# A change to a kernel

A Trainium2 kernel in raw Bass. Each change is traced through the code before it is run; then its result is given, and at the end why.

## The inputs

From the reference program:

~~~python
kernel_name = 'mk_conv_preact_d4_conv_nchw16_29c659'
~~~

The reference program's inputs, by name, type and shape:

~~~text
x: float32 [1, 16, 2048, 2048]
L0_conv_weights: float32 [15, 16, 16]
L0_conv_bias: float32 [15]
L1_conv_weights: float32 [15, 16, 16]
L1_conv_bias: float32 [15]
L2_conv_weights: float32 [15, 16, 16]
L2_conv_bias: float32 [15]
L3_conv_weights: float32 [15, 16, 16]
L3_conv_bias: float32 [15]
~~~

## The kernel

This version passes the check below. Parts that the changes do not touch are left out, as marked.

~~~python
import itertools
from contextlib import ExitStack
import numpy as np
import concourse.bass as bass
from concourse import mybir
LAYERS = 4
CH = 16
BLK = 128
PAIR = 2 * CH
SUB = 4
RANGE = 64
WROWS = 2
WIDE = PAIR * WROWS
COLS = BLK // WIDE
CHUNKS = RANGE // WROWS
REGIONS = CHUNKS // COLS
BANK_REGIONS = 4
MARKS = 2
DATA = PAIR * SUB
EIGHT = 2 * DATA + MARKS * COLS
VW = RANGE // SUB // 2 * EIGHT
QUAD = 4
HALF_AT = 16
BY_STRIP = 2
V_SLOTS = 2 * QUAD
ROWS = 6 * CH
FEATS = 5 * CH
EPS = 1e-5
U_, V_, E_, B_, P_, Q_ = (slice(CH * k, CH * k + CH) for k in range(6))
(D_DIA, D_GAM, D_TRACE, D_RHO, D_TOTAL, R_DIA, SWAP, R_GAM, SAME, S_DIA, S_GAM, ALL_TRACE, R_RHO, S_RHO,
 ALL_TOTAL) = range(15)
def quads(n):
    nb = n // BLK
# ... lines 34 to 43 left out
        count = [len(plain[r]) for r in ranges]
        def left(xyz):
            x, y, z = xyz
            return (count[0] - x - y, count[1] - 3 + x, count[2] - z, count[3] - 6 + z + y)
# ... lines 48 to 52 left out
        for special, (r, use), (s, other) in ((tri[0], (2 * J, x), (2 * J + 1, 3 - x)),
                                              (rect, (2 * J, y), (2 * K + 1, 3 - y)),
                                              (tri[1], (2 * K, z), (2 * K + 1, 3 - z))):
# ... lines 56 to 65 left out
def pair_tiles(n):
    return [tile for group in quads(n)[0] for tile in group]
def quad_ranges(n):
    return [list(dict.fromkeys(piece[2] for tile in group for piece in tile)) for group in quads(n)[0]]
# ... lines 70 to 81 left out
    row = np.arange(RANGE)[:, None]
# ... lines 83 to 85 left out
        for lo, hi, r, J, half in tile:
# ... lines 87 to 99 left out
        for at, g, j, width in strip:
# ... lines 101 to 104 left out
def as_units(z):
    count, _, n = z.shape
    twos = z[:count - 1].reshape(count // 2, 2, BLK, n).transpose(0, 2, 1, 3)
    return np.ascontiguousarray(twos).reshape(count // 2, BLK, 2 * n), np.ascontiguousarray(z[count - 1, :, 0:n // 2])
def put_back(twos_out, half_out, diag_out, n):
    count = len(strips(n))
    o = np.zeros((count, BLK, n), np.float32)
    o[:count - 1] = twos_out.reshape(count // 2, BLK, 2, n).transpose(0, 2, 1, 3).reshape(count - 1, BLK, n)
    o[count - 1, :, 0:n // 2] = half_out
    o = o.reshape(count, SUB, 2, CH, n)
    upper = np.zeros((CH, n, n), np.float32)
    lower = np.zeros((CH, n, n), np.float32)
    for q, strip in enumerate(strips(n)):
        for at, g, j, width in strip:
            upper[:, SUB * g:SUB * g + SUB, j:j + width] = o[q, :, 0, :, at:at + width].transpose(1, 0, 2)
            lower[:, SUB * g:SUB * g + SUB, j:j + width] = o[q, :, 1, :, at:at + width].transpose(1, 0, 2)
    i = np.arange(n)
    res = np.where((i[:, None] > i[None])[None], lower.transpose(0, 2, 1), upper)
    res[:, i, i] = diag_out.transpose(1, 0, 2).reshape(CH, n)
    return res[None]
def constants(n):
    eye = np.eye
    part = np.arange(BLK)
    sub_of, half, chan_of = part // PAIR, part // CH % 2, part % CH
# ... lines 129 to 147 left out
    one = np.ones(BLK)
    pieces = {
        "ident": eye(BLK),
        "sub": (sub_of[:, None] == np.arange(SUB)).astype(np.float64),
        "v_sub": (v_sub[:, None] == np.arange(SUB)).astype(np.float64),
        "v_own": (part[:, None] % WROWS == np.arange(WROWS)).astype(np.float64),
        "pair": ((v_half * CH + v_chan)[:, None] == np.arange(PAIR)) / n,
# ... lines 155 to 172 left out
    where, at = {}, 0
# ... lines 174 to 176 left out
        where[name] = (v.shape[0], at, v.shape[1])
        at += v.shape[1]
    return blob, where
def build(nc, n, v, twos, half, dia, dia_pair, weights, biases, const_f32, twos_out, half_out, out_dia, where):
    F32 = mybir.dt.float32
    ALU, ACT, AX = mybir.AluOpType, mybir.ActivationFunctionType, mybir.AxisListType
    nb = n // BLK
    sums = n // 2 // PAIR
# ... lines 185 to 187 left out
    spans = quad_ranges(n)
    _, late_block, late_quads = quads(n)
# ... lines 190 to 194 left out
    BANK = min(512, n)
# ... lines 196 to 198 left out
    with ctx:
        def sb(name, shape, dt=F32):
            return ctx.enter_context(nc.sbuf_tensor(name, shape, dt))
        def sem(name):
            return ctx.enter_context(nc.semaphore(name))
        Z_OWN = 15
# ... lines 205 to 209 left out
        after = min(V_SLOTS * VW // n, 8) // 2
        TWOS = own_twos + after
# ... lines 212 to 219 left out
        def stores_of(d):
            return 3 if d == 0 else 2 if d < BY_STRIP else 1
        def stored(d, turn):
            return 16 * (turn if d >= BY_STRIP else turn - 1 + stores_of(d))
        def strip_buf(u, k):
            return home(u)[0] if units[u] == (half_strip,) else home(u)[0][:, k * n:(k + 1) * n]
        const = sb("const", [BLK, const_f32.shape[1]])
# ... lines 227 to 238 left out
        gram_own = sb("gram_own", [BLK, PAIR])
        dia_in = sb("dia_in", [BLK, nb, CH])
        dia_cov = sb("dia_cov", [FEATS, FEATS])
        bias_sb = sb("bias_sb", [1, LAYERS, 15])
        beta = sb("beta", [1, LAYERS])
        step_m = sb("step_m", [97, LAYERS, ROWS])
        step_mean = sb("step_mean", [97, LAYERS, ROWS])
        state = sb("state", [ROWS, FEATS + 1])
# ... lines 247 to 255 left out
        col = sb("col", [ROWS, 8])
# ... lines 257 to 260 left out
        k_all = rs[0:1, :, :].rearrange("p r f -> p (r f)")[:, 0:BLK]
        k_col = sb("k_col", [BLK, 1])
        ones = col_sum[0:1, :, :].rearrange("p b c -> p (b c)")
        wsize = LAYERS * 6 * ROWS
        place_size = 2 * wsize + 4 * LAYERS * CH
        early_size = place_size + LAYERS * 15 * CH + 2 * nb * FEATS + LAYERS * ROWS
        early_slots = -(-(early_size + sums * PAIR) // n)
        early_use = ring_own[:, Z_OWN - early_slots:, :].rearrange("p s w -> p (s w)")
        part_sum = ring_own[:, Z_OWN - 1, n // 2:n // 2 + sums * PAIR].rearrange("p (s c) -> p s c", c=PAIR)
        place_buf = early_use[0:CH, 0:place_size]
        at = place_size + LAYERS * 15 * CH
        wt = early_use[0:CH, place_size:at].rearrange("p (l k o) -> p l k o", l=LAYERS, k=15)
        dia2 = early_use[:, at:at + nb * FEATS].rearrange("p (b f) -> p b f", f=FEATS)
        dia2s = early_use[:, at + nb * FEATS:at + 2 * nb * FEATS].rearrange("p (b f) -> p b f", f=FEATS)
        brow = early_use[0:1, at + 2 * nb * FEATS:early_size].rearrange("p (l r) -> p l r", l=LAYERS)
        place = [place_buf[:, m * wsize:(m + 1) * wsize].rearrange("p (l r o) -> p l r o", l=LAYERS, r=6)
                 for m in range(2)]
        wtmp = place_buf[:, 2 * wsize:place_size].rearrange("p (k l o) -> p k l o", k=4, l=LAYERS)
        ps = ctx.enter_context(nc.psum_tensor("ps", [BLK, 8, 512], F32))
        def regions(q):
            half = ps[:, q % 2 * 4:q % 2 * 4 + 4, 0:BANK_REGIONS * (WIDE + MARKS)]
            return half.rearrange("p b (m w) -> p b m w", m=BANK_REGIONS)
        late = slice(late_block * per_block, (late_block + 1) * per_block)
        dia_acc = ps[0:FEATS, 0, 512 - FEATS:512]
        def c(name):
            rows, at, width = where[name]
            return const[0:rows, at:at + width]
# ... lines 288 to 294 left out
        def pairs_of(s):
            got = vbuf[:, s]
            return bass.AP(got.tensor, got.offset, [list(got.ap[0]), [SUB, PAIR], [EIGHT, RANGE // SUB // 2],
                                                    [DATA + MARKS * COLS, 2], [1, SUB]])
# ... lines 299 to 301 left out
        const_in, dia_loaded, weights_in = sem("const_in"), sem("dia_loaded"), sem("weights_in")
        dia_scaled, dia_multiplied, dia_cov_done = sem("dia_scaled"), sem("dia_multiplied"), sem("dia_cov_done")
        gram_done, summed, sum_added = sem("gram_done"), sem("summed"), sem("sum_added")
        gram_staged, gram_added, rows_added = sem("gram_staged"), sem("gram_added"), sem("rows_added")
        spread_early, spread_late = sem("spread_early"), sem("spread_late")
        rs_done, ones_done = sem("rs_done"), sem("ones_done")
        place_done, matrices_in, beta_done = sem("place_done"), sem("matrices_in"), sem("beta_done")
        pool_own, dve_own = sem("pool_own"), sem("dve_own")
        to_pe, from_pe = sem("to_pe"), sem("from_pe")
        f2_ready, f2_done, root_in, root_out = sem("f2_ready"), sem("f2_done"), sem("root_in"), sem("root_out")
# ... lines 312 to 317 left out
        def _(sp):
            def load(d):
                sp.dma_start(two_buf[d % TWOS], twos[d]).then_inc(z_in[d % TWOS], 16)
            for layer in range(LAYERS):
                sp.dma_start(wt[:, layer], weights[layer].rearrange("k c o -> c k o")).then_inc(weights_in, 16)
                sp.dma_start(bias_sb[:, layer], biases[layer].rearrange("(z k) -> z k", z=1)).then_inc(weights_in, 16)
            for t in range(0, len(tiles), 2):
                s = t % V_SLOTS
                if t >= V_SLOTS:
                    sp.wait_ge(gram_done, t - V_SLOTS + 2)
                    sp.wait_ge(summed, t - V_SLOTS + 2)
                sp.dma_start(early[:, s * VW:(s + 2) * VW], v[t // 2]).then_inc(v_in[s // 2], 16)
                if t == V_SLOTS - 2:
                    sp.dma_start(const[:, :], const_f32).then_inc(const_in, 16)
                    sp.dma_start(dia2[:, :, :], dia_pair).then_inc(dia_loaded, 16)
                    sp.dma_start(dia_in[:, :, :], dia).then_inc(dia_loaded, 16)
            sp.wait_ge(matrices_in, 16 * 13)
            sp.wait_ge(dia_cov_done, 1)
            for d in range(own_twos - 1):
                load(d)
            sp.dma_start(half_buf, half).then_inc(z_in[TWOS], 16)
            sp.wait_ge(gram_done, len(tiles))
            sp.wait_ge(summed, len(tiles))
            for d in range(own_twos, TWOS):
                load(d)
            sp.wait_ge(from_pe, 1)
            load(own_twos - 1)
            for d in range(TWOS, half_strip // 2):
                sp.wait_ge(z_out[d % TWOS], stored(d % TWOS, d // TWOS))
                load(d)
            for s in range(TWOS):
                sp.wait_ge(z_out[s], stored(s, len(range(s, half_strip // 2, TWOS))))
            sp.wait_ge(z_out[TWOS], 16)
            sp.wait_ge(dia_out, 16 * 4)
        @block.gpsimd
        def _(pool):
            own = [0]
            def link(ins):
                own[0] += 1
                ins.then_inc(pool_own, 1)
                pool.wait_ge(pool_own, own[0])
            def add_quad(q):
                got = stage[:, q % 2].rearrange("p (m e) w -> p m e w", e=2)
                total = gram_all[:, :, 0:WIDE].rearrange("p (m e) w -> p m e w", e=2)
                pool.wait_ge(gram_staged, q + 1)
                if q:
                    pool.wait_ge(rows_added, q)
                for k, r in enumerate(spans[q]):
                    rows = row_sum[:, r * REGIONS:(r + 1) * REGIONS].rearrange("p (m e) -> p m e", e=2)
                    for e in range(2):
                        last = nc.gpsimd.tensor_tensor(rows[:, :, e], rows[:, :, e],
                                                       got[:, :, e, k if e else WIDE + k], ALU.add)
                last.then_inc(rows_added, 1)
                if q == len(spans) - 1:
                    pool.wait_ge(rows_added, len(spans))
                    pool.wait_ge(matrices_in, 16 * 13)
                    nc.gpsimd.tensor_tensor(spread[:, late], row_sum[:, late].unsqueeze(2).to_broadcast([BLK, per_block, SUB]),
                                            c("v_sub").unsqueeze(1).to_broadcast([BLK, per_block, SUB]),
                                            ALU.mult).then_inc(spread_late, 1)
                if q:
                    pool.wait_ge(gram_added, q)
                for e in range(2):
                    at = MARKS if e else 0
                    last = nc.gpsimd.tensor_tensor(total[:, :, e], total[:, :, e], got[:, :, e, at:at + WIDE], ALU.add)
                last.then_inc(gram_added, 1)
            link(nc.gpsimd.memset(gram_all[:, :, :], 0.0))
            link(nc.gpsimd.memset(col_sum[:, :, :], 0.0))
            link(nc.gpsimd.memset(row_sum[:, :], 0.0))
            pool.wait_ge(weights_in, 16 * 2 * LAYERS)
            coefs, mean_coefs = place
            def w(k):
                return wt[:, :, k, :]
            def put(dst, a, b, op=ALU.add):
                link(nc.gpsimd.tensor_tensor(dst, a, b, op))
            def neg(dst, a):
                link(nc.gpsimd.tensor_scalar(dst, a, -1.0, None, ALU.mult))
            link(nc.gpsimd.memset(coefs, 0.0))
            link(nc.gpsimd.memset(mean_coefs, 0.0))
            UR, VR, ER, BR, PR, QR = range(6)
            for rb, (r, s_, d, on_u, on_v) in ((UR, (R_RHO, S_RHO, D_RHO, SAME, SWAP)),
                                               (VR, (R_GAM, S_GAM, D_GAM, SWAP, SAME))):
                put(coefs[:, :, rb, U_], w(r), w(on_u))
                put(coefs[:, :, rb, V_], w(s_), w(on_v))
                put(coefs[:, :, rb, B_], w(r), w(s_))
                put(coefs[:, :, rb, E_], coefs[:, :, rb, B_], w(d))
            tr, ts, td, tk = (wtmp[:, k] for k in range(4))
            for tmp, a, b in ((tr, R_RHO, R_GAM), (ts, S_RHO, S_GAM), (td, D_RHO, D_GAM)):
                put(tmp, w(a), w(b))
            link(nc.gpsimd.tensor_scalar(wtmp[:, 0:3], wtmp[:, 0:3], 1.0 / n, None, ALU.mult))
            link(nc.gpsimd.tensor_scalar(tk, w(ALL_TOTAL), 1.0 / n, None, ALU.mult))
            eb = coefs[:, :, ER]
            bb = coefs[:, :, BR]
            put(eb[:, :, U_], w(R_DIA), tr)
            put(eb[:, :, V_], w(S_DIA), ts)
            put(eb[:, :, B_], eb[:, :, U_], eb[:, :, V_])
            put(eb[:, :, E_], eb[:, :, B_], w(D_DIA))
            put(eb[:, :, E_], eb[:, :, E_], td)
            put(coefs[:, :, PR, P_], w(SAME), w(SWAP))
            put(coefs[:, :, QR, Q_], w(SAME), w(SWAP), ALU.subtract)
            both = coefs[:, :, PR, P_]
            put(eb[:, :, E_], eb[:, :, E_], both)
            neg(bb[:, :, U_], tr)
            neg(bb[:, :, V_], ts)
            put(bb[:, :, E_], bb[:, :, U_], bb[:, :, V_])
            put(bb[:, :, B_], bb[:, :, E_], both)
            put(bb[:, :, E_], bb[:, :, E_], td, ALU.subtract)
            link(nc.gpsimd.tensor_copy(mean_coefs, coefs))
            mb = mean_coefs
            def more(rb, cols, a, op=ALU.add):
                put(mb[:, :, rb, cols], mb[:, :, rb, cols], a, op)
            for rb, r, s_ in ((UR, R_RHO, S_RHO), (VR, R_GAM, S_GAM), (ER, R_DIA, S_DIA)):
                more(rb, U_, w(s_))
                more(rb, V_, w(r))
            for cols in (U_, V_, E_, B_):
                more(UR, cols, w(ALL_TOTAL))
                more(ER, cols, w(ALL_TRACE))
                more(ER, cols, tk)
                more(BR, cols, tk, ALU.subtract)
            more(UR, E_, w(D_TOTAL))
            more(ER, E_, w(D_TRACE))
            more(ER, U_, ts)
            more(ER, V_, tr)
            more(BR, U_, ts, ALU.subtract)
            more(BR, V_, tr, ALU.subtract)
            link(nc.gpsimd.tensor_scalar(td, w(D_TOTAL), 1.0 / n, None, ALU.mult))
            more(ER, E_, td)
            own[0] += 1
            nc.gpsimd.tensor_tensor(mb[:, :, BR, E_], mb[:, :, BR, E_], td, ALU.subtract).then_inc(pool_own, 1)
            pool.wait_ge(pool_own, own[0])
            nc.gpsimd.memset(col[:, 7:8], 0.0).then_inc(place_done, 1)
            for t, tile in enumerate(tiles):
                pool.wait_ge(summed, t + 1)
                if t:
                    pool.wait_ge(sum_added, t)
                blocks = list(dict.fromkeys(piece[3] for piece in tile))
                for J in blocks:
                    lo = min(piece[0] for piece in tile if piece[3] == J)
                    hi = max(piece[1] for piece in tile if piece[3] == J)
                    last = nc.gpsimd.tensor_tensor(col_sum[lo:hi, J], col_sum[lo:hi, J], part_sum[lo:hi, t % sums], ALU.add)
                last.then_inc(sum_added, 1)
                if t % QUAD == 1 and t > QUAD:
                    add_quad(t // QUAD - 1)
            add_quad(len(spans) - 1)
            pool.wait_ge(gram_added, len(spans))
            left = REGIONS // 2
            while left:
# ... lines 464 to 469 left out
            nc.gpsimd.tensor_tensor(rs[:, 0, 3 * CH:4 * CH], gram_own[:, 0:CH], gram_own[:, CH:], ALU.add)
            nc.gpsimd.tensor_tensor(rs[:, 1, 4 * CH:], gram_own[:, 0:CH], gram_own[:, CH:], ALU.subtract).then_inc(rs_done, 1)
            pool.wait_ge(to_pe, 1)
            nc.gpsimd.memset(ones, 1.0).then_inc(ones_done, 1)
        @block.scalar
        def _(act):
            for q in range(len(spans)):
                act.wait_ge(gram_done, QUAD * (q + 1))
                if q >= 2:
                    act.wait_ge(gram_added, q - 1)
                nc.scalar.activation(stage[:, q % 2].rearrange("p (b m) w -> p b m w", m=BANK_REGIONS),
                                     regions(q), ACT.Copy).then_inc(gram_staged, 1)
                if q == 1:
                    act.wait_ge(dia_multiplied, 1)
                    nc.scalar.activation(dia_cov[:, :], dia_acc, ACT.Copy).then_inc(dia_cov_done, 1)
                if q == 5:
                    act.wait_ge(place_done, 1)
                if 5 <= q < 17:
                    m, rb = divmod(q - 5, 6)
                    dst = (step_m, step_mean)[m]
                    act.dma_start(dst[rb * CH:(rb + 1) * CH], place[m][:, :, rb, :]).then_inc(matrices_in, 16)
                if q == 17:
                    act.wait_ge(beta_done, 1)
                    act.dma_start(step_mean[96:97], brow[:, :, :]).then_inc(matrices_in, 16)
                if q == max(len(spans) - 2, 17):
                    act.wait_ge(matrices_in, 16 * 13)
                    act.wait_ge(rows_added, len(spans) - late_quads)
                    for a in range(SUB):
                        for first, end in [p for p in ((0, late.start), (late.stop, groups)) if p[0] < p[1]]:
# ... lines 499 to 501 left out
            def root(layer):
                act.wait_ge(root_in, layer + 1)
                nc.scalar.activation(col[:, 4:5], col[:, 3:4], ACT.Sqrt).then_inc(root_out, 1)
# ... lines 505 to 534 left out
        def _(dve):
            own = [0]
            def link(ins):
                own[0] += 1
                ins.then_inc(dve_own, 1)
                dve.wait_ge(dve_own, own[0])
            tt = nc.vector.tensor_tensor
            for t in range(len(tiles)):
                s = t % V_SLOTS
                dve.wait_ge(v_in[s // 2], 16 * (t // V_SLOTS + 1))
                if t >= sums:
                    dve.wait_ge(sum_added, t - sums + 1)
                nc.vector.tensor_reduce(
                    part_sum[:, t % sums],
                    pairs_of(s), AX.XYZ, ALU.add).then_inc(summed, 1)
                if t == 4:
                    dve.wait_ge(const_in, 16)
                    dve.wait_ge(dia_loaded, 32)
                    tt(dia2s[:, :, :], dia2[:, :, :], c("dia_scale").unsqueeze(1).to_broadcast([BLK, nb, FEATS]),
                       ALU.mult).then_inc(dia_scaled, 1)
                    nc.vector.tensor_copy(f1[:, :, 2 * CH:3 * CH], dia_in[:, :, :])
                    nc.vector.tensor_reduce(feat_sum[:, 2 * CH:], dia_in[:, :, :].rearrange("p b c -> p c b"), AX.X, ALU.add)
                    nc.vector.tensor_copy(state[:, 0:FEATS], c("state"))
                    link(nc.vector.tensor_copy(state_t[:, :], c("state_t")))
                if t == 8:
                    dve.wait_ge(weights_in, 16 * 2 * LAYERS)
                    link(nc.vector.tensor_reduce(beta[:, :], bias_sb[:, :, :], AX.X, ALU.add))
                    link(nc.vector.memset(brow[:, :, :], 0.0))
                    nc.vector.tensor_copy(brow[:, :, 0:4 * CH],
                                          beta[:, :].unsqueeze(2).to_broadcast([1, LAYERS, 4 * CH])).then_inc(beta_done, 1)
                    link(nc.vector.memset(rs[:, :, :], 0.0))
                    link(nc.vector.memset(normed[:, :], 0.0))
                    nc.vector.memset(normed[96:97, FEATS:FEATS + 1], 1.0)
                    nc.vector.memset(m80[:, :, :], 0.0)
                    link(nc.vector.memset(mean_row[:, :], 0.0))
                if t == 12:
                    dve.wait_ge(dia_cov_done, 1)
                    link(tt(dia_cov[:, :], dia_cov[:, :], c("blocks"), ALU.mult))
            dve.wait_ge(matrices_in, 16 * 13)
            dve.wait_ge(sum_added, len(tiles))
            dve.wait_ge(from_pe, 1)
            by_row = ps[:, 0, 0:nb * PAIR].rearrange("p (b c) -> p b c", c=PAIR)
            nc.vector.scalar_tensor_tensor(f1[:, :, 0:CH], col_sum[:, :, CH:], 1.0 / n, by_row[:, :, 0:CH],
# ... lines 578 to 678 left out
        def _(pe):
            mm = nc.tensor.matmul
            def quad(parity, turn):
                for slot in range(QUAD * parity, QUAD * parity + QUAD):
                    opens, closes = slot % QUAD == 0, slot % QUAD == QUAD - 1
                    if slot % 2 == 0:
                        pe.wait_ge(v_in[slot // 2], 16 * (turn + 1))
                    for k in range(CHUNKS):
                        m, lane = k // COLS, k % COLS * WIDE
                        last = mm(regions(parity)[lane:lane + WIDE, m // BANK_REGIONS, m % BANK_REGIONS],
                                  chunk(slot, k, False), chunk(slot, k, True),
                                  start=opens and m % BANK_REGIONS == 0,
                                  stop=closes and m % BANK_REGIONS == BANK_REGIONS - 1)
                    last.then_inc(gram_done, 1)
            quad(0, 0)
            quad(1, 0)
            pe.wait_ge(gram_staged, 1)
            pe.wait_ge(dia_scaled, 1)
            for b in range(nb):
                last = mm(dia_acc, dia2s[:, b], dia2[:, b], start=b == 0, stop=b == nb - 1)
            last.then_inc(dia_multiplied, 1)
            pe.wait_ge(dia_cov_done, 1)
            with pe.Fori(1, len(spans) // 2) as turn:
                pe.wait_ge(gram_staged, 2 * turn - 1)
                quad(0, turn)
                pe.wait_ge(gram_staged, 2 * turn)
                quad(1, turn)
            moving = const[:, 0:256].bitcast(mybir.dt.bfloat16)
            def spin(count, bank):
                for _ in range(count):
                    mm(ps[:, bank, 0:512], moving[:, 0:BLK], moving, start=True, stop=True)
            def by_rows(b):
                for h in range(2):
                    first = b * per_block + h * per_block // 2
                    last = mm(ps[64 * h:64 * h + 64, 0, b * PAIR:(b + 1) * PAIR],
                              spread[:, first:first + per_block // 2].rearrange("p g a -> p (g a)"),
                              c("pair"), start=True, stop=True)
                return last
            one = ident[0:1, 0:1]
            pe.wait_ge(gram_staged, len(spans) - 1)
            pe.wait_ge(spread_early, 1)
            for b in range(nb):
                if b != late_block:
                    by_rows(b)
            spin(3, 1)
            pe.wait_ge(spread_late, 1)
            by_rows(late_block).then_inc(from_pe, 1)
            spin(6, 1)
            pe.wait_ge(to_pe, 1)
            mm(ps[:, 2, 0:3 * CH], c("mean"), feat_sum[:, :], start=True, stop=True).then_inc(from_pe, 1)
            spin(9, 1)
            pe.wait_ge(to_pe, 2)
            cov = ps[0:FEATS, 3, 0:FEATS]
            for b in range(nb):
                mm(cov, f1[:, b], f1[:, b], start=b == 0, stop=False)
            pe.wait_ge(to_pe, 3)
            mm(ps[0:ROWS, 0, 0:1], mean_row[:, :], one, start=True, stop=True)
            mm(ps[0:FEATS, 0, 1:2], m80[:, 0], one, start=True, stop=True)
            mm(cov, m80[:, 1], m80[:, 0], start=False, stop=False)
            pe.wait_ge(rs_done, 1)
            mm(cov, c("gram_p"), rs[:, 0], start=False, stop=False)
            mm(cov, c("gram_q"), rs[:, 1], start=False, stop=True).then_inc(from_pe, 1)
            spin(3, 1)
            pe_in = 4
            for layer in range(LAYERS):
                if layer > 1:
                    spin(3, 7)
                pe.wait_ge(to_pe, pe_in)
                mm(ps[0:ROWS, 0, 0:1], c("centre"), state[:, FEATS:], start=True, stop=True)
                mm(ps[0:ROWS, 1, 0:FEATS], state_t[:, :], phi[:, :], start=True, stop=True).then_inc(from_pe, 1)
                if layer == 1:
                    pe.wait_ge(f2_done, 1)
                if layer:
                    spin(3, 7)
                pe.wait_ge(to_pe, pe_in + 1)
                mm(ps[0:ROWS, 2, 0:1], c("energy"), col[:, 2:3], start=True, stop=False)
                mm(ps[0:ROWS, 2, 0:1], c("energy_mean"), col[:, 1:2], start=False, stop=True).then_inc(from_pe, 1)
                if layer:
                    spin(9, 7)
                else:
                    pe.wait_ge(gram_staged, len(spans))
                    for b in range(nb):
                        last = nc.tensor.transpose(ps[0:FEATS, 4 + b * BLK // BANK, b * BLK % BANK:b * BLK % BANK + BLK],
                                                   f1[:, b], ident)
# ... lines 763 to 767 left out
                mm(ps[0:FEATS, 0, 256:256 + ROWS], normed[0:ROWS, 0:FEATS], step_m[0:ROWS, layer],
                   start=True, stop=True).then_inc(from_pe, 1)
                pe_in += 3
            spin(3, 7)
            pe.wait_ge(to_pe, pe_in)
            mm(ps[0:1, 2, 0:CH], m_col[:, :], state_t[:, P_], start=True, stop=True)
            mm(ps[:, 0, 0:CH], c("spread_p"), state_t[:, P_], start=True, stop=False)
# ... lines 775 to 815 left out
def kernel(x, **inputs):
# ... lines 817 to 820 left out
    def dram(name, a):
        arrays[name] = a
        aps[name] = nc.dram_tensor(name, a.shape, mybir.dt.from_np(a.dtype), kind="ExternalInput").ap()
        return aps[name]
    x = np.asarray(x)
    n = x.shape[2]
    nb = n // BLK
    blob, where = constants(n)
    pairs, twos_in, half_in = lay_out(x)
    on_diagonal = x[0][:, np.arange(n), np.arange(n)].reshape(CH, nb, BLK).transpose(2, 1, 0)
    twice = np.zeros((BLK, nb, FEATS), np.float32)
    twice[:, :, 3 * CH:4 * CH] = on_diagonal
    twice[:, :, 4 * CH:] = on_diagonal
    v = dram("pairs", pairs)
    twos = dram("strip_in", twos_in)
    half = dram("half_in", half_in)
    dia = dram("dia", np.ascontiguousarray(on_diagonal))
    dia_pair = dram("dia_pair", twice)
    ws = [dram(f"weights{k}", np.ascontiguousarray(inputs[f"L{k}_conv_weights"])) for k in range(LAYERS)]
    bs = [dram(f"bias{k}", np.ascontiguousarray(inputs[f"L{k}_conv_bias"])) for k in range(LAYERS)]
    cf = dram("const_f32", blob)
    twos_out = nc.dram_tensor("out", twos_in.shape, mybir.dt.float32, kind="ExternalOutput").ap()
    half_out = nc.dram_tensor("half_out", half_in.shape, mybir.dt.float32, kind="ExternalOutput").ap()
    out_dia = nc.dram_tensor("out_dia", (4, CH, n // 4), mybir.dt.float32, kind="ExternalOutput").ap()
    build(nc, n, v, twos, half, dia, dia_pair, ws, bs, cf, twos_out, half_out, out_dia, where)
    r = run_bass_kernel_spmd(nc, [arrays], core_ids=[0])
    return put_back(*(np.asarray(r.results[0][k]) for k in ("out", "half_out", "out_dia")), n)
~~~

## The check

Each version is built for the chip and then run in the instruction-level simulator with its race detector on. The run must end, and the outputs must be finite and agree with the reference within bounds. A version can fail by a data race, a semaphore race, a deadlock, NaN or inf, wrong values, a read of memory that it has not written, or a refusal by the build. The simulator fills memory that was never written with NaN and refuses most reads of bytes that still belong to an earlier tile. The race detector takes semaphore waits and drains, with what follows from them, as order. Queue order serves between TensorE's matmuls and transposes, except in the row-tile case below; on another engine it does not order a compute instruction's write after an earlier compute instruction's read, whatever the distance. It also counts as data races, when nothing orders them, two engines on one PSUM bank and 32-partition quadrant, reads included; two matmuls from different row tiles of one tiling mode into one bank and quadrant; and two Pool instructions in which different Q7 cores both read or both write the same 16 partitions, the cores being counted from each operand's start partition. A wait on an engine's compute instruction covers its earlier compute instructions. Most reads of SBUF or PSUM bytes last written under another tensor's name are refused, padding included.

## Change 1, to the kernel above

~~~diff
--- before.py
+++ after.py
@@ -20,6 +20,8 @@
 EIGHT = 2 * DATA + MARKS * COLS
 VW = RANGE // SUB // 2 * EIGHT
 QUAD = 4
+DIA_TURN = 3
+PLACE_FROM = 8
 HALF_AT = 16
 BY_STRIP = 2
 V_SLOTS = 2 * QUAD
@@ -122,6 +124,50 @@
     res = np.where((i[:, None] > i[None])[None], lower.transpose(0, 2, 1), upper)
     res[:, i, i] = diag_out.transpose(1, 0, 2).reshape(CH, n)
     return res[None]
+def matrix_terms(n):
+    U, V, E, B, P, Q = range(6)
+    step = np.zeros((6, 6, 15))
+    for row, rho, s, d, on_u, on_v in ((U, R_RHO, S_RHO, D_RHO, SAME, SWAP), (V, R_GAM, S_GAM, D_GAM, SWAP, SAME)):
+        step[row, U, [rho, on_u]] += 1
+        step[row, V, [s, on_v]] += 1
+        step[row, B, [rho, s]] += 1
+        step[row, E, [rho, s, d]] += 1
+    step[E, U, [R_RHO, R_GAM]] += 1 / n
+    step[E, V, [S_RHO, S_GAM]] += 1 / n
+    step[E, U, R_DIA] += 1
+    step[E, V, S_DIA] += 1
+    step[E, B] += step[E, U] + step[E, V]
+    step[E, E] += step[E, B]
+    step[E, E, [D_RHO, D_GAM]] += 1 / n
+    step[E, E, [D_DIA, SAME, SWAP]] += 1
+    step[B, U, [R_RHO, R_GAM]] -= 1 / n
+    step[B, V, [S_RHO, S_GAM]] -= 1 / n
+    step[B, B] += step[B, U] + step[B, V]
+    step[B, E] += step[B, B]
+    step[B, E, [D_RHO, D_GAM]] -= 1 / n
+    step[B, B, [SAME, SWAP]] += 1
+    step[P, P, [SAME, SWAP]] += 1
+    step[Q, Q, SAME] += 1
+    step[Q, Q, SWAP] -= 1
+    more = np.zeros((6, 6, 15))
+    for row, rho, s in ((U, R_RHO, S_RHO), (V, R_GAM, S_GAM), (E, R_DIA, S_DIA)):
+        more[row, U, s] += 1
+        more[row, V, rho] += 1
+    for o in (U, V, E, B):
+        more[U, o, ALL_TOTAL] += 1
+        more[E, o, ALL_TRACE] += 1
+        more[E, o, ALL_TOTAL] += 1 / n
+        more[B, o, ALL_TOTAL] -= 1 / n
+    more[U, E, D_TOTAL] += 1
+    more[E, E, D_TRACE] += 1
+    more[E, E, D_TOTAL] += 1 / n
+    more[B, E, D_TOTAL] -= 1 / n
+    for row, by in ((E, 1 / n), (B, -1 / n)):
+        more[row, U, [S_RHO, S_GAM]] += by
+        more[row, V, [R_RHO, R_GAM]] += by
+    def listed(a):
+        return [(o, k, a[:, o, k]) for o in range(6) for k in range(15) if a[:, o, k].any()]
+    return listed(step), listed(more)
 def constants(n):
     eye = np.eye
     part = np.arange(BLK)
@@ -148,6 +194,7 @@
     one = np.ones(BLK)
     pieces = {
         "ident": eye(BLK),
+        "terms": np.repeat(np.array([by for part in matrix_terms(n) for _, _, by in part]).T, CH, axis=0),
         "sub": (sub_of[:, None] == np.arange(SUB)).astype(np.float64),
         "v_sub": (v_sub[:, None] == np.arange(SUB)).astype(np.float64),
         "v_own": (part[:, None] % WROWS == np.arange(WROWS)).astype(np.float64),
@@ -177,7 +224,7 @@
         where[name] = (v.shape[0], at, v.shape[1])
         at += v.shape[1]
     return blob, where
-def build(nc, n, v, twos, half, dia, dia_pair, weights, biases, const_f32, twos_out, half_out, out_dia, where):
+def build(nc, n, v, twos, half, dia, weights, biases, const_f32, twos_out, half_out, out_dia, where):
     F32 = mybir.dt.float32
     ALU, ACT, AX = mybir.AluOpType, mybir.ActivationFunctionType, mybir.AxisListType
     nb = n // BLK
@@ -239,8 +286,8 @@
         gram_own = sb("gram_own", [BLK, PAIR])
         dia_in = sb("dia_in", [BLK, nb, CH])
         dia_cov = sb("dia_cov", [FEATS, FEATS])
-        bias_sb = sb("bias_sb", [1, LAYERS, 15])
-        beta = sb("beta", [1, LAYERS])
+        bias_sb = sb("bias_sb", [97, LAYERS, 15])
+        beta = sb("beta", [97, LAYERS])
         step_m = sb("step_m", [97, LAYERS, ROWS])
         step_mean = sb("step_mean", [97, LAYERS, ROWS])
         state = sb("state", [ROWS, FEATS + 1])
@@ -261,21 +308,15 @@
         k_all = rs[0:1, :, :].rearrange("p r f -> p (r f)")[:, 0:BLK]
         k_col = sb("k_col", [BLK, 1])
         ones = col_sum[0:1, :, :].rearrange("p b c -> p (b c)")
-        wsize = LAYERS * 6 * ROWS
-        place_size = 2 * wsize + 4 * LAYERS * CH
-        early_size = place_size + LAYERS * 15 * CH + 2 * nb * FEATS + LAYERS * ROWS
-        early_slots = -(-(early_size + sums * PAIR) // n)
+        early_size = LAYERS * 16 * CH + 2 * nb * FEATS
+        early_slots = -(-(early_size + n // 2 + sums * PAIR) // n)
         early_use = ring_own[:, Z_OWN - early_slots:, :].rearrange("p s w -> p (s w)")
         part_sum = ring_own[:, Z_OWN - 1, n // 2:n // 2 + sums * PAIR].rearrange("p (s c) -> p s c", c=PAIR)
-        place_buf = early_use[0:CH, 0:place_size]
-        at = place_size + LAYERS * 15 * CH
-        wt = early_use[0:CH, place_size:at].rearrange("p (l k o) -> p l k o", l=LAYERS, k=15)
+        at = LAYERS * 15 * CH
+        wt = early_use[0:ROWS, 0:at].rearrange("p (k l o) -> p k l o", l=LAYERS, k=15)
         dia2 = early_use[:, at:at + nb * FEATS].rearrange("p (b f) -> p b f", f=FEATS)
         dia2s = early_use[:, at + nb * FEATS:at + 2 * nb * FEATS].rearrange("p (b f) -> p b f", f=FEATS)
-        brow = early_use[0:1, at + 2 * nb * FEATS:early_size].rearrange("p (l r) -> p l r", l=LAYERS)
-        place = [place_buf[:, m * wsize:(m + 1) * wsize].rearrange("p (l r o) -> p l r o", l=LAYERS, r=6)
-                 for m in range(2)]
-        wtmp = place_buf[:, 2 * wsize:place_size].rearrange("p (k l o) -> p k l o", k=4, l=LAYERS)
+        part_w = early_use[0:ROWS, at + 2 * nb * FEATS:at + 2 * nb * FEATS + LAYERS * CH].rearrange("p (l o) -> p l o", l=LAYERS)
         ps = ctx.enter_context(nc.psum_tensor("ps", [BLK, 8, 512], F32))
         def regions(q):
             half = ps[:, q % 2 * 4:q % 2 * 4 + 4, 0:BANK_REGIONS * (WIDE + MARKS)]
@@ -305,7 +346,9 @@
         gram_staged, gram_added, rows_added = sem("gram_staged"), sem("gram_added"), sem("rows_added")
         spread_early, spread_late = sem("spread_early"), sem("spread_late")
         rs_done, ones_done = sem("rs_done"), sem("ones_done")
-        place_done, matrices_in, beta_done = sem("place_done"), sem("matrices_in"), sem("beta_done")
+        matrices_in, biases_in = sem("matrices_in"), sem("biases_in")
+        mean_cleared = sem("mean_cleared")
+        dia_cleared, dia_built = sem("dia_cleared"), sem("dia_built")
         pool_own, dve_own = sem("pool_own"), sem("dve_own")
         to_pe, from_pe = sem("to_pe"), sem("from_pe")
         f2_ready, f2_done, root_in, root_out = sem("f2_ready"), sem("f2_done"), sem("root_in"), sem("root_out")
@@ -318,9 +361,6 @@
         def _(sp):
             def load(d):
                 sp.dma_start(two_buf[d % TWOS], twos[d]).then_inc(z_in[d % TWOS], 16)
-            for layer in range(LAYERS):
-                sp.dma_start(wt[:, layer], weights[layer].rearrange("k c o -> c k o")).then_inc(weights_in, 16)
-                sp.dma_start(bias_sb[:, layer], biases[layer].rearrange("(z k) -> z k", z=1)).then_inc(weights_in, 16)
             for t in range(0, len(tiles), 2):
                 s = t % V_SLOTS
                 if t >= V_SLOTS:
@@ -329,9 +369,8 @@
                 sp.dma_start(early[:, s * VW:(s + 2) * VW], v[t // 2]).then_inc(v_in[s // 2], 16)
                 if t == V_SLOTS - 2:
                     sp.dma_start(const[:, :], const_f32).then_inc(const_in, 16)
-                    sp.dma_start(dia2[:, :, :], dia_pair).then_inc(dia_loaded, 16)
                     sp.dma_start(dia_in[:, :, :], dia).then_inc(dia_loaded, 16)
-            sp.wait_ge(matrices_in, 16 * 13)
+            sp.wait_ge(matrices_in, 1)
             sp.wait_ge(dia_cov_done, 1)
             for d in range(own_twos - 1):
                 load(d)
@@ -370,7 +409,7 @@
                 last.then_inc(rows_added, 1)
                 if q == len(spans) - 1:
                     pool.wait_ge(rows_added, len(spans))
-                    pool.wait_ge(matrices_in, 16 * 13)
+                    pool.wait_ge(matrices_in, 1)
                     nc.gpsimd.tensor_tensor(spread[:, late], row_sum[:, late].unsqueeze(2).to_broadcast([BLK, per_block, SUB]),
                                             c("v_sub").unsqueeze(1).to_broadcast([BLK, per_block, SUB]),
                                             ALU.mult).then_inc(spread_late, 1)
@@ -383,68 +422,33 @@
             link(nc.gpsimd.memset(gram_all[:, :, :], 0.0))
             link(nc.gpsimd.memset(col_sum[:, :, :], 0.0))
             link(nc.gpsimd.memset(row_sum[:, :], 0.0))
-            pool.wait_ge(weights_in, 16 * 2 * LAYERS)
-            coefs, mean_coefs = place
-            def w(k):
-                return wt[:, :, k, :]
-            def put(dst, a, b, op=ALU.add):
-                link(nc.gpsimd.tensor_tensor(dst, a, b, op))
-            def neg(dst, a):
-                link(nc.gpsimd.tensor_scalar(dst, a, -1.0, None, ALU.mult))
-            link(nc.gpsimd.memset(coefs, 0.0))
-            link(nc.gpsimd.memset(mean_coefs, 0.0))
-            UR, VR, ER, BR, PR, QR = range(6)
-            for rb, (r, s_, d, on_u, on_v) in ((UR, (R_RHO, S_RHO, D_RHO, SAME, SWAP)),
-                                               (VR, (R_GAM, S_GAM, D_GAM, SWAP, SAME))):
-                put(coefs[:, :, rb, U_], w(r), w(on_u))
-                put(coefs[:, :, rb, V_], w(s_), w(on_v))
-                put(coefs[:, :, rb, B_], w(r), w(s_))
-                put(coefs[:, :, rb, E_], coefs[:, :, rb, B_], w(d))
-            tr, ts, td, tk = (wtmp[:, k] for k in range(4))
-            for tmp, a, b in ((tr, R_RHO, R_GAM), (ts, S_RHO, S_GAM), (td, D_RHO, D_GAM)):
-                put(tmp, w(a), w(b))
-            link(nc.gpsimd.tensor_scalar(wtmp[:, 0:3], wtmp[:, 0:3], 1.0 / n, None, ALU.mult))
-            link(nc.gpsimd.tensor_scalar(tk, w(ALL_TOTAL), 1.0 / n, None, ALU.mult))
-            eb = coefs[:, :, ER]
-            bb = coefs[:, :, BR]
-            put(eb[:, :, U_], w(R_DIA), tr)
-            put(eb[:, :, V_], w(S_DIA), ts)
-            put(eb[:, :, B_], eb[:, :, U_], eb[:, :, V_])
-            put(eb[:, :, E_], eb[:, :, B_], w(D_DIA))
-            put(eb[:, :, E_], eb[:, :, E_], td)
-            put(coefs[:, :, PR, P_], w(SAME), w(SWAP))
-            put(coefs[:, :, QR, Q_], w(SAME), w(SWAP), ALU.subtract)
-            both = coefs[:, :, PR, P_]
-            put(eb[:, :, E_], eb[:, :, E_], both)
-            neg(bb[:, :, U_], tr)
-            neg(bb[:, :, V_], ts)
-            put(bb[:, :, E_], bb[:, :, U_], bb[:, :, V_])
-            put(bb[:, :, B_], bb[:, :, E_], both)
-            put(bb[:, :, E_], bb[:, :, E_], td, ALU.subtract)
-            link(nc.gpsimd.tensor_copy(mean_coefs, coefs))
-            mb = mean_coefs
-            def more(rb, cols, a, op=ALU.add):
-                put(mb[:, :, rb, cols], mb[:, :, rb, cols], a, op)
-            for rb, r, s_ in ((UR, R_RHO, S_RHO), (VR, R_GAM, S_GAM), (ER, R_DIA, S_DIA)):
-                more(rb, U_, w(s_))
-                more(rb, V_, w(r))
-            for cols in (U_, V_, E_, B_):
-                more(UR, cols, w(ALL_TOTAL))
-                more(ER, cols, w(ALL_TRACE))
-                more(ER, cols, tk)
-                more(BR, cols, tk, ALU.subtract)
-            more(UR, E_, w(D_TOTAL))
-            more(ER, E_, w(D_TRACE))
-            more(ER, U_, ts)
-            more(ER, V_, tr)
-            more(BR, U_, ts, ALU.subtract)
-            more(BR, V_, tr, ALU.subtract)
-            link(nc.gpsimd.tensor_scalar(td, w(D_TOTAL), 1.0 / n, None, ALU.mult))
-            more(ER, E_, td)
-            own[0] += 1
-            nc.gpsimd.tensor_tensor(mb[:, :, BR, E_], mb[:, :, BR, E_], td, ALU.subtract).then_inc(pool_own, 1)
-            pool.wait_ge(pool_own, own[0])
-            nc.gpsimd.memset(col[:, 7:8], 0.0).then_inc(place_done, 1)
+            nc.gpsimd.memset(dia2[:, :, :], 0.0).then_inc(dia_cleared, 1)
+            pool.wait_ge(dia_cleared, 1)
+            def matrices():
+                step_terms, more_terms = matrix_terms(n)
+                by = c("terms")
+                pool.wait_ge(weights_in, 16)
+                pool.wait_ge(const_in, 16)
+                pool.wait_ge(mean_cleared, 1)
+                link(nc.gpsimd.memset(step_m[0:ROWS], 0.0))
+                yield
+                for i, (o, k, _) in enumerate(step_terms):
+                    dst = step_m[0:ROWS, :, o * CH:(o + 1) * CH]
+                    link(nc.gpsimd.tensor_scalar(part_w, wt[:, k], by[:, i:i + 1], None, ALU.mult))
+                    link(nc.gpsimd.tensor_tensor(dst, dst, part_w, ALU.add))
+                    if i % 2:
+                        yield
+                link(nc.gpsimd.tensor_copy(step_mean[0:ROWS], step_m[0:ROWS]))
+                yield
+                for i, (o, k, _) in enumerate(more_terms):
+                    j = len(step_terms) + i
+                    dst = step_mean[0:ROWS, :, o * CH:(o + 1) * CH]
+                    link(nc.gpsimd.tensor_scalar(part_w, wt[:, k], by[:, j:j + 1], None, ALU.mult))
+                    link(nc.gpsimd.tensor_tensor(dst, dst, part_w, ALU.add))
+                    if i % 2:
+                        yield
+                nc.gpsimd.drain().then_inc(matrices_in, 1)
+            between = matrices()
             for t, tile in enumerate(tiles):
                 pool.wait_ge(summed, t + 1)
                 if t:
@@ -455,6 +459,9 @@
                     hi = max(piece[1] for piece in tile if piece[3] == J)
                     last = nc.gpsimd.tensor_tensor(col_sum[lo:hi, J], col_sum[lo:hi, J], part_sum[lo:hi, t % sums], ALU.add)
                 last.then_inc(sum_added, 1)
+                if t >= PLACE_FROM:
+                    pool.wait_ge(sum_added, t + 1)
+                    next(between, None)
                 if t % QUAD == 1 and t > QUAD:
                     add_quad(t // QUAD - 1)
             add_quad(len(spans) - 1)
@@ -473,6 +480,8 @@
             nc.gpsimd.memset(ones, 1.0).then_inc(ones_done, 1)
         @block.scalar
         def _(act):
+            act.dma_start(wt[:, :, :, :].rearrange("p k l o -> p (k l o)"), weights).then_inc(weights_in, 16)
+            act.dma_start(bias_sb[96:97, :, :].rearrange("p l k -> p (l k)"), biases).then_inc(biases_in, 16)
             for q in range(len(spans)):
                 act.wait_ge(gram_done, QUAD * (q + 1))
                 if q >= 2:
@@ -480,19 +489,16 @@
                 nc.scalar.activation(stage[:, q % 2].rearrange("p (b m) w -> p b m w", m=BANK_REGIONS),
                                      regions(q), ACT.Copy).then_inc(gram_staged, 1)
                 if q == 1:
+                    act.wait_ge(dia_loaded, 16)
+                    act.wait_ge(dia_cleared, 1)
+                    for first in (3 * CH, 4 * CH):
+                        nc.scalar.activation(dia2[:, :, first:first + CH], dia_in[:, :, :], ACT.Copy).then_inc(dia_built, 1)
+                if q == DIA_TURN * 2 - 1:
                     act.wait_ge(dia_multiplied, 1)
                     nc.scalar.activation(dia_cov[:, :], dia_acc, ACT.Copy).then_inc(dia_cov_done, 1)
-                if q == 5:
-                    act.wait_ge(place_done, 1)
-                if 5 <= q < 17:
-                    m, rb = divmod(q - 5, 6)
-                    dst = (step_m, step_mean)[m]
-                    act.dma_start(dst[rb * CH:(rb + 1) * CH], place[m][:, :, rb, :]).then_inc(matrices_in, 16)
-                if q == 17:
-                    act.wait_ge(beta_done, 1)
-                    act.dma_start(step_mean[96:97], brow[:, :, :]).then_inc(matrices_in, 16)
-                if q == max(len(spans) - 2, 17):
-                    act.wait_ge(matrices_in, 16 * 13)
+                if q == len(spans) - 2:
+                    act.wait_ge(const_in, 16)
+                    act.wait_ge(matrices_in, 1)
                     act.wait_ge(rows_added, len(spans) - late_quads)
                     for a in range(SUB):
                         for first, end in [p for p in ((0, late.start), (late.stop, groups)) if p[0] < p[1]]:
@@ -547,30 +553,33 @@
                 nc.vector.tensor_reduce(
                     part_sum[:, t % sums],
                     pairs_of(s), AX.XYZ, ALU.add).then_inc(summed, 1)
-                if t == 4:
+                if t == 12:
                     dve.wait_ge(const_in, 16)
-                    dve.wait_ge(dia_loaded, 32)
+                    dve.wait_ge(dia_loaded, 16)
+                    dve.wait_ge(dia_built, 2)
                     tt(dia2s[:, :, :], dia2[:, :, :], c("dia_scale").unsqueeze(1).to_broadcast([BLK, nb, FEATS]),
                        ALU.mult).then_inc(dia_scaled, 1)
                     nc.vector.tensor_copy(f1[:, :, 2 * CH:3 * CH], dia_in[:, :, :])
                     nc.vector.tensor_reduce(feat_sum[:, 2 * CH:], dia_in[:, :, :].rearrange("p b c -> p c b"), AX.X, ALU.add)
                     nc.vector.tensor_copy(state[:, 0:FEATS], c("state"))
                     link(nc.vector.tensor_copy(state_t[:, :], c("state_t")))
-                if t == 8:
-                    dve.wait_ge(weights_in, 16 * 2 * LAYERS)
-                    link(nc.vector.tensor_reduce(beta[:, :], bias_sb[:, :, :], AX.X, ALU.add))
-                    link(nc.vector.memset(brow[:, :, :], 0.0))
-                    nc.vector.tensor_copy(brow[:, :, 0:4 * CH],
-                                          beta[:, :].unsqueeze(2).to_broadcast([1, LAYERS, 4 * CH])).then_inc(beta_done, 1)
+                if t == 1:
+                    nc.vector.memset(step_mean[96:97], 0.0).then_inc(mean_cleared, 1)
+                if t == 16:
+                    dve.wait_ge(biases_in, 16)
+                    dve.wait_ge(mean_cleared, 1)
+                    link(nc.vector.tensor_reduce(beta[96:97], bias_sb[96:97], AX.X, ALU.add))
+                    nc.vector.tensor_copy(step_mean[96:97, :, 0:4 * CH],
+                                          beta[96:97].unsqueeze(2).to_broadcast([1, LAYERS, 4 * CH]))
                     link(nc.vector.memset(rs[:, :, :], 0.0))
                     link(nc.vector.memset(normed[:, :], 0.0))
                     nc.vector.memset(normed[96:97, FEATS:FEATS + 1], 1.0)
                     nc.vector.memset(m80[:, :, :], 0.0)
                     link(nc.vector.memset(mean_row[:, :], 0.0))
-                if t == 12:
+                if t == 8 * DIA_TURN:
                     dve.wait_ge(dia_cov_done, 1)
                     link(tt(dia_cov[:, :], dia_cov[:, :], c("blocks"), ALU.mult))
-            dve.wait_ge(matrices_in, 16 * 13)
+            dve.wait_ge(matrices_in, 1)
             dve.wait_ge(sum_added, len(tiles))
             dve.wait_ge(from_pe, 1)
             by_row = ps[:, 0, 0:nb * PAIR].rearrange("p (b c) -> p b c", c=PAIR)
@@ -692,21 +701,23 @@
                     last.then_inc(gram_done, 1)
             quad(0, 0)
             quad(1, 0)
-            pe.wait_ge(gram_staged, 1)
+            def turns(first, end):
+                with pe.Fori(first, end) as turn:
+                    pe.wait_ge(gram_staged, 2 * turn - 1)
+                    quad(0, turn)
+                    pe.wait_ge(gram_staged, 2 * turn)
+                    quad(1, turn)
+            turns(1, DIA_TURN)
+            pe.wait_ge(gram_staged, 2 * DIA_TURN - 1)
             pe.wait_ge(dia_scaled, 1)
             for b in range(nb):
                 last = mm(dia_acc, dia2s[:, b], dia2[:, b], start=b == 0, stop=b == nb - 1)
             last.then_inc(dia_multiplied, 1)
-            pe.wait_ge(dia_cov_done, 1)
-            with pe.Fori(1, len(spans) // 2) as turn:
-                pe.wait_ge(gram_staged, 2 * turn - 1)
-                quad(0, turn)
-                pe.wait_ge(gram_staged, 2 * turn)
-                quad(1, turn)
-            moving = const[:, 0:256].bitcast(mybir.dt.bfloat16)
-            def spin(count, bank):
+            turns(DIA_TURN, len(spans) // 2)
+            moving = const[:, 0:192].bitcast(mybir.dt.bfloat16)
+            def spin(count):
                 for _ in range(count):
-                    mm(ps[:, bank, 0:512], moving[:, 0:BLK], moving, start=True, stop=True)
+                    mm(ps[:, 1, BLK:512], moving[:, 0:BLK], moving, start=True, stop=True)
             def by_rows(b):
                 for h in range(2):
                     first = b * per_block + h * per_block // 2
@@ -720,13 +731,13 @@
             for b in range(nb):
                 if b != late_block:
                     by_rows(b)
-            spin(3, 1)
+            spin(4)
             pe.wait_ge(spread_late, 1)
             by_rows(late_block).then_inc(from_pe, 1)
-            spin(6, 1)
+            spin(11)
             pe.wait_ge(to_pe, 1)
             mm(ps[:, 2, 0:3 * CH], c("mean"), feat_sum[:, :], start=True, stop=True).then_inc(from_pe, 1)
-            spin(9, 1)
+            spin(14)
             pe.wait_ge(to_pe, 2)
             cov = ps[0:FEATS, 3, 0:FEATS]
             for b in range(nb):
@@ -738,23 +749,22 @@
             pe.wait_ge(rs_done, 1)
             mm(cov, c("gram_p"), rs[:, 0], start=False, stop=False)
             mm(cov, c("gram_q"), rs[:, 1], start=False, stop=True).then_inc(from_pe, 1)
-            spin(3, 1)
+            spin(6)
             pe_in = 4
             for layer in range(LAYERS):
-                if layer > 1:
-                    spin(3, 7)
+                if layer:
+                    spin(4)
                 pe.wait_ge(to_pe, pe_in)
                 mm(ps[0:ROWS, 0, 0:1], c("centre"), state[:, FEATS:], start=True, stop=True)
                 mm(ps[0:ROWS, 1, 0:FEATS], state_t[:, :], phi[:, :], start=True, stop=True).then_inc(from_pe, 1)
                 if layer == 1:
                     pe.wait_ge(f2_done, 1)
-                if layer:
-                    spin(3, 7)
+                spin(5)
                 pe.wait_ge(to_pe, pe_in + 1)
                 mm(ps[0:ROWS, 2, 0:1], c("energy"), col[:, 2:3], start=True, stop=False)
                 mm(ps[0:ROWS, 2, 0:1], c("energy_mean"), col[:, 1:2], start=False, stop=True).then_inc(from_pe, 1)
                 if layer:
-                    spin(9, 7)
+                    spin(13)
                 else:
                     pe.wait_ge(gram_staged, len(spans))
                     for b in range(nb):
@@ -768,7 +778,7 @@
                 mm(ps[0:FEATS, 0, 256:256 + ROWS], normed[0:ROWS, 0:FEATS], step_m[0:ROWS, layer],
                    start=True, stop=True).then_inc(from_pe, 1)
                 pe_in += 3
-            spin(3, 7)
+            spin(4)
             pe.wait_ge(to_pe, pe_in)
             mm(ps[0:1, 2, 0:CH], m_col[:, :], state_t[:, P_], start=True, stop=True)
             mm(ps[:, 0, 0:CH], c("spread_p"), state_t[:, P_], start=True, stop=False)
@@ -828,20 +838,18 @@
     blob, where = constants(n)
     pairs, twos_in, half_in = lay_out(x)
     on_diagonal = x[0][:, np.arange(n), np.arange(n)].reshape(CH, nb, BLK).transpose(2, 1, 0)
-    twice = np.zeros((BLK, nb, FEATS), np.float32)
-    twice[:, :, 3 * CH:4 * CH] = on_diagonal
-    twice[:, :, 4 * CH:] = on_diagonal
     v = dram("pairs", pairs)
     twos = dram("strip_in", twos_in)
     half = dram("half_in", half_in)
     dia = dram("dia", np.ascontiguousarray(on_diagonal))
-    dia_pair = dram("dia_pair", twice)
-    ws = [dram(f"weights{k}", np.ascontiguousarray(inputs[f"L{k}_conv_weights"])) for k in range(LAYERS)]
-    bs = [dram(f"bias{k}", np.ascontiguousarray(inputs[f"L{k}_conv_bias"])) for k in range(LAYERS)]
+    by_layer = np.stack([np.asarray(inputs[f"L{k}_conv_weights"]) for k in range(LAYERS)])
+    by_channel = by_layer.transpose(2, 1, 0, 3).reshape(CH, 15 * LAYERS * CH)
+    ws = dram("weights", np.ascontiguousarray(np.tile(by_channel, (6, 1))))
+    bs = dram("biases", np.concatenate([np.asarray(inputs[f"L{k}_conv_bias"]) for k in range(LAYERS)])[None])
     cf = dram("const_f32", blob)
     twos_out = nc.dram_tensor("out", twos_in.shape, mybir.dt.float32, kind="ExternalOutput").ap()
     half_out = nc.dram_tensor("half_out", half_in.shape, mybir.dt.float32, kind="ExternalOutput").ap()
     out_dia = nc.dram_tensor("out_dia", (4, CH, n // 4), mybir.dt.float32, kind="ExternalOutput").ap()
-    build(nc, n, v, twos, half, dia, dia_pair, ws, bs, cf, twos_out, half_out, out_dia, where)
+    build(nc, n, v, twos, half, dia, ws, bs, cf, twos_out, half_out, out_dia, where)
     r = run_bass_kernel_spmd(nc, [arrays], core_ids=[0])
     return put_back(*(np.asarray(r.results[0][k]) for k in ("out", "half_out", "out_dia")), n)
~~~

### Trace

1. Hunks in order.
- `DIA_TURN = 3`, `PLACE_FROM = 8`: new constants.
- `matrix_terms`, `"terms"`: host coefficients, a 96-row piece of `const`.
- `build` loses `dia_pair`; `bias_sb`, `beta` become 97 partitions.
- `early_use`: `wt` is [96, 15, 4, 16], then `dia2`, `dia2s`, `part_w`; `place`, `brow`, `wtmp` go.
- Semaphores: `biases_in`, `mean_cleared`, `dia_cleared`, `dia_built` added; `place_done`, `beta_done` removed.
- SP: weight, bias, `dia2` loads go; `matrices_in` target 1.
- Pool: `dia2` memset; generator `matrices()` writes `step_m`, `step_mean`, stepped from tile 8.
- ACT: weight and bias DMAs; `dia2` copies at q = 1; `dia_acc` read at q = 5.
- DVE: blocks move to t = 12, 16, 24; `step_mean[96:97]` written directly.
- PE: `dia_acc` group (bank 0) after turn 2; `pe.wait_ge(dia_cov_done, 1)` removed; `spin` always writes bank 1, columns 128 to 511.
- Host: one `weights` [96, 960], one `biases` [1, 60].

2. Layout. `wt` takes columns 0 to 959 (15·4·16), matching `by_channel` in (k, l, o) order. `early_size` = 1024 + 160·nb includes the 64 columns of `part_w`. `early_slots`·n ≥ `early_size` + n/2 + n/2 (`sums * PAIR` = n/2), so the early region ends at or before the start of the last slot, below `part_sum`. `terms` has 6·16 = 96 rows, aligned with `wt[:, k]` and `step_m[0:ROWS]`.

3. `dia2`. Pool `memset(dia2...).then_inc(dia_cleared, 1)`; ACT waits `dia_cleared` 1 and `dia_loaded` 16 (only `dia_in` increments it now), writes columns 48 to 63 and 64 to 79, raising `dia_built` to 2. DVE at t = 12 waits `dia_built` 2 before reading. Does a cycle form? ACT q = 1 needs `gram_done` 8, from `quad(0, 0)` and `quad(1, 0)`, which need no DVE tile. PE reads `dia2s`, `dia2` after `dia_scaled` 1, which follows from those waits. No cycle, and every byte is written before its read.

4. Pool generator. The `dia2` memset is followed by `pool.wait_ge(dia_cleared, 1)`. Each `next` follows `pool.wait_ge(sum_added, t + 1)`; every instruction inside is `link`ed, so `part_w` write, read and rewrite are ordered. All operands start at partition 0. `mean_cleared` comes at DVE t = 1, before tile 8. After a `yield`, the last `link` wait stands before the next tile add or `add_quad`.

5. Does the generator finish? Step terms per column block: U has R_RHO, R_GAM, SAME, SWAP, R_DIA (5); V 5; B has six r/s terms plus SAME, SWAP (8); E those 8 plus three D terms (11); P 2; Q 2: 33 terms, 16 yields. More terms: U 7, V 7, E 4, B 2: 20 terms, 10 yields. With two lone yields, 28 yields, so the 29th call reaches `drain().then_inc(matrices_in, 1)`: t = 8 + 28 = 36. The passing code needs ACT q = 17 to reach `matrices_in` 208, so at least 18 quads and 72 tiles exist. The increment is issued at tile 36, and ACT waits for it only at q ≥ 16.

6. `step_mean[96:97]`. DVE memset at t = 1, then `dve.wait_ge(mean_cleared, 1)` at t = 16 before the broadcast copy; `beta` is `link`ed; `biases_in` 16 covers `bias_sb[96:97]`. The copy carries no increment, but later `link`ed DVE instructions cover it. Pool writes only partitions 0 to 95. The readers of `step_mean` are left out.

7. PE counts. `regions(q)` uses banks 0 to 3 for even q, columns 0 to 263 (4·66); `dia_acc` is bank 0, partitions 0 to 79, columns 432 to 511. `turns(1, 3)`: turn 1 waits `gram_staged` 1 and 2 (q = 2, 3); turn 2 waits 3 and 4 (q = 4, 5). Then `pe.wait_ge(gram_staged, 5)`: ACT has finished copying q = 4 from banks 0 to 3, so the `dia_acc` group writes bank 0 after that read. `dia_multiplied` becomes 1.

8. ACT at q = 5 (`DIA_TURN * 2 - 1`): copies `regions(5)` (banks 4 to 7, `gram_staged` 6), waits `dia_multiplied` 1, then `activation(dia_cov[:, :], dia_acc, ACT.Copy).then_inc(dia_cov_done, 1)` reads bank 0, quadrants 0 to 2.

9. What does PE do next? `turns(3, ...)`, turn 3: `pe.wait_ge(gram_staged, 5)`, already met; `quad(0, 3)` waits `v_in[0]` ≥ 64, then k = 0 (m = 0, lane 0) writes bank 0, partitions 0 to 63, and k = 1 partitions 64 to 127. Does anything order these against the read of step 8? The removed line `pe.wait_ge(dia_cov_done, 1)` did.
- `gram_staged` 5 comes from the q = 4 copy, earlier on ACT than the read.
- `v_in[0]` 64 comes from the SP load at t = 24, gated on `gram_done` 18 and `summed` 18. `gram_done` 18 is PE's own quad 4; `summed` 18 is DVE tile 17, and DVE waits `dia_cov_done` only at t = 24, after that tile's reduce.
- The read waits `dia_multiplied`, which covers the `dia_acc` group, not the quad 6 matmuls behind it.
- `v_in[1]` 64 needs `summed` 20, also before t = 24.
Neither direction is ordered. The Trainium skill, "PSUM — Partial Sum Buffer", states that a TensorE write and a ScalarE read on one bank and quadrant collide even at disjoint columns. Columns 0 to 65 against 432 to 511 of bank 0, quadrants 0 to 2, is that pair, and the check counts it as a data race.

10. Values there: `start=True` clears the bank's written-bits, not data, and columns 432 to 511 are not rewritten, so `dia_cov` would be numerically right. No deadlock stands before this point: DVE t = 12 needs only q = 1.

11. `spin`. `moving` is 192 fp32 = 384 bf16 columns, matching 128:512. It now writes bank 1 in the layer loop, where bank 7 served. `mm(ps[0:ROWS, 1, 0:FEATS], ...).then_inc(from_pe, 1)` is followed by `spin(5)` with no wait on `to_pe`. An engine reading that bank 1 result after `from_pe` is unordered with those spins, on quadrants 0 to 2. The reader's lines are left out, so this second conflict is likely but unconfirmed, and it lies far later. `spin(4)` before `spread_late` follows `gram_staged` len − 1, which covers the last even quad.

12. Weighing. Steps 2 to 7 close; no printed operand breaks a space or alignment rule, and `matrices_in` is reached. The unordered pair of step 9 rests on printed lines, holds on every schedule since the detector counts only waits and drains, with what follows from them, as order between engines, and is met at quad 6, early in the run. The bank 1 spins of step 11 rank second. The forecast is a data race on PSUM bank 0 between ACT's read of `dia_acc` and the matmuls of `quad(0, 3)`.

Verdict before the run: it fails with a data race (chance of passing: 3 in 100).

### Result

The version failed with a data race.

~~~text
PsumBankConflict: PSUM bank conflict (core 0): Activation READ(ps) and the earlier PE WRITE(ps) both use PSUM bank 0, partitions 0-31, and nothing orders them: the earlier instruction is PE instruction #791 and engine Activation is only synchronized with PE instructions through #784.
Prior Instruction I-5688 :  PE Matmult out=[dt.float32@ps_set+198:[[4096, 64], [1, 66]]] in=[dt.float32@early_set+388:[[16640, 128], [2, 66]], dt.float32@early_set+392:[[16640, 128], [2, 64]]] start_tensor_calc=False stop_tensor_calc=False tile_size=(128, 64) tile_position=(0, 0) 
Current Instruction I-2536 : ACT Activation wait:S[dia_multiplied]>=1 out=[dt.float32@dia_cov_set:[[80, 80], [1, 80]]] in=[dt.float32@ps_set+432:[[4096, 80], [1, 80]], 0, 1, 0] func=ActivationFunctionType.Copy  update:S[dia_cov_done]++1
~~~

## Trying a fix

Step 9 found this: #791, seven past #784 (the `dia_acc` group's end), is `quad(0, 3)`'s k = 6 at column 198, unordered with ACT's read at 432. PE needs `dia_cov_done` again. Step 11's `spin(5)` likely repeats the slip; bank 7 serves.

~~~diff
--- before.py
+++ after.py
@@ -714,9 +714,10 @@
                 last = mm(dia_acc, dia2s[:, b], dia2[:, b], start=b == 0, stop=b == nb - 1)
             last.then_inc(dia_multiplied, 1)
+            pe.wait_ge(dia_cov_done, 1)
             turns(DIA_TURN, len(spans) // 2)
             moving = const[:, 0:192].bitcast(mybir.dt.bfloat16)
-            def spin(count):
+            def spin(count, bank=1):
                 for _ in range(count):
-                    mm(ps[:, 1, BLK:512], moving[:, 0:BLK], moving, start=True, stop=True)
+                    mm(ps[:, bank, BLK:512], moving[:, 0:BLK], moving, start=True, stop=True)
             def by_rows(b):
                 for h in range(2):
@@ -754,5 +755,5 @@
             for layer in range(LAYERS):
                 if layer:
-                    spin(4)
+                    spin(4, 7 if layer > 1 else 1)
                 pe.wait_ge(to_pe, pe_in)
                 mm(ps[0:ROWS, 0, 0:1], c("centre"), state[:, FEATS:], start=True, stop=True)
@@ -760,10 +761,10 @@
                 if layer == 1:
                     pe.wait_ge(f2_done, 1)
-                spin(5)
+                spin(5, 7)
                 pe.wait_ge(to_pe, pe_in + 1)
                 mm(ps[0:ROWS, 2, 0:1], c("energy"), col[:, 2:3], start=True, stop=False)
                 mm(ps[0:ROWS, 2, 0:1], c("energy_mean"), col[:, 1:2], start=False, stop=True).then_inc(from_pe, 1)
                 if layer:
-                    spin(13)
+                    spin(13, 7)
                 else:
                     pe.wait_ge(gram_staged, len(spans))
@@ -779,5 +780,5 @@
                    start=True, stop=True).then_inc(from_pe, 1)
                 pe_in += 3
-            spin(4)
+            spin(4, 7)
             pe.wait_ge(to_pe, pe_in)
             mm(ps[0:1, 2, 0:CH], m_col[:, :], state_t[:, P_], start=True, stop=True)
~~~

The wait orders ACT's read before quad 6; quads 0 to 5 already suffice for ACT's q = 5, so no cycle forms. Layer spins return to bank 7: `rs_done` covers the last quad's read in layer 0, `f2_done` the later ones. Layer 1's opening spin stays on bank 1, whose reader has likely finished by then. Left-out readers are the remaining risk, so a pass is likely but not certain. Chance of passing: 80 in 100.

The patched version passed the check.

The pass confirms that the patched version leaves no reported conflict; it was not run on a chip. The restored wait cures the fault and gives up the overlap of quad 6 with ScalarE's copy of `dia_acc`. The `spin` hunks rest on left-out readers and were not run alone, so no run shows that they were needed. They give up the change's single spin bank.

## Why change 1 failed

The Trainium skill, "PSUM — Partial Sum Buffer", decides it: a TensorE write and a ScalarE read on one bank and quadrant collide even at disjoint columns. It reports an error status and mostly wrong reads, so a run on a chip would go wrong whenever the two overlap. Before the change, `pe.wait_ge(dia_cov_done, 1)` held PE until ScalarE had copied `dia_acc` out.

The trace in hindsight. Step 9 decided it, by the right cause.

Step 5 is false: "U 7, V 7 ... 20 terms, 10 yields". U holds S_RHO, S_GAM, S_DIA, ALL_TOTAL and ALL_TRACE, so the counts are U 5, V 5, E 4, B 2: 16 terms, 8 yields. The total is 26 yields, not 28, and the drain comes at the 27th call, t = 34, not 36. The conclusion stands.

Step 4's "every instruction inside is `link`ed" passes over the closing `drain`, which increments `matrices_in` and carries no `link`; the order of the `part_w` accesses stands.

Step 10's "`dia_cov` would be numerically right" is false where the read and the matmuls overlap: the columns keep their data, but a colliding read mostly returns wrong values.

Steps 6 and 11 rested on left-out readers. Step 11's bank 1 conflict stays unconfirmed: the failing run stopped earlier, and the patched version moved `spin(5)` to bank 7 in the same run that restored the wait.

To carry over. When a change moves a matmul group or drops a wait behind it, and another engine reads the result from PSUM, check that PE's next write to that bank and quadrant is still ordered after the read. A wait on the reader's completion semaphore gives that order, and so does a wait on the increment of a later compute instruction of the reader's engine, or of an engine that had already waited for the read. The same holds for any two engines on one bank and quadrant. Disjoint columns do not replace that order.
